# A change to a kernel

A Trainium2 kernel in raw Bass. Each change is traced through the code before it is run; then its result is given, and at the end why.

## The inputs

From the reference program:

~~~python
kernel_name = 'mk_adj_ffn_d2_adj_r2_dc3b48'
~~~

The reference program's inputs, by name, type and shape:

~~~text
x: float32 [32, 256, 128]
adj: float32 [32, 256, 256]
L0_gnn_W_rel: float32 [128, 128]
L0_gnn_b_rel: float32 [128]
L0_gnn_W_root: float32 [128, 128]
L0_gnn_ln_gamma: float32 [128]
L0_gnn_ln_beta: float32 [128]
L0_ffn_Wr: float32 [128, 8]
L0_ffn_br: float32 [8]
L0_ffn_W1: float32 [8, 128, 256]
L0_ffn_b1: float32 [8, 256]
L0_ffn_W2: float32 [8, 256, 128]
L0_ffn_b2: float32 [8, 128]
L0_ffn_gamma: float32 [128]
L0_ffn_beta: float32 [128]
L1_gnn_W_t: float32 [128, 128]
L1_gnn_b_t: float32 [128]
L1_gnn_W_h: float32 [128, 128]
L1_gnn_theta: float32 [128, 128]
L1_ffn_router_w: float32 [8, 128]
L1_ffn_w1: float32 [8, 341, 128]
L1_ffn_w2: float32 [8, 128, 341]
L1_ffn_w3: float32 [8, 341, 128]
~~~

## The kernel

This version passes the check below. Parts that the changes do not touch are left out, as marked.

~~~python
import concourse.bass as bass
from concourse import mybir
from contextlib import ExitStack
P = 128
UNROLL = 4
PEEL = 12
LN_EPS = 1e-5
DEG_EPS = 1e-6
def pipeline(eng, count, lag, step, peel=PEEL):
    whole = count // UNROLL
    for n in range(peel):
        step(n, n % UNROLL)
# ... lines 13 to 17 left out
def live(n, lag, count):
    return not isinstance(n, int) or 0 <= n - lag < count
def reused(eng, done, m, depth, per=1):
    if not isinstance(m, int) or m >= depth:
        eng.wait_ge(done, (m - depth + 1) * per)
def build(nc, x, adj, W_rel, b_rel, W_root, g_gamma, g_beta, Wr, br, W1, b1, W2, b2, f_gamma, f_beta,
# ... lines 24 to 28 left out
    B, S, D = x.shape
    T = S // P
    NT = B * T
    E, _, F = W1.shape
    FC = F // P
    K = 2
# ... lines 35 to 38 left out
    ROW = D + 4
# ... lines 40 to 42 left out
    with ctx:
        def sb(name, shape, dt=F32):
            return ctx.enter_context(nc.sbuf_tensor(name, shape, dt))
        def pb(name, shape):
            return ctx.enter_context(nc.psum_tensor(name, shape, F32))
        def sem(name):
            return ctx.enter_context(nc.semaphore(name))
        def dram(name, shape, dt=F32):
            return nc.dram_tensor(name, shape, dt, kind="Internal").ap()
        adjT_dram = dram("adjT_dram", (B, P, T * S))
        X = sb("X", [P, NT, D])
# ... lines 54 to 60 stand in the diff
        half = sb("half", [P, NT])
        NROW = 2 + 16 + 8
# ... lines 63 to 65 left out
        brel = sb("brel", [P, D])
        ones = sb("ones", [P, P])
# ... lines 68 to 71 left out
        fgam = sb("fgam", [P, D])
        fbet = sb("fbet", [P, D])
        rank_e = sb("rank_e", [P, E])
        wk = sb("wk", [P, B, K])
# ... lines 76 to 80 left out
        oh = sb("oh", [P, B, K, E])
# ... lines 82 to 85 left out
        bt_row = sb("bt_row", [1, D])
        norm = sb("norm", [P, NT])
# ... lines 88 to 94 stand in the diff
        etab_i = sb("etab_i", [1, NG], mybir.dt.int32)
        gidx = sb("gidx", [P, NG])
        tok_id = sb("tok_id", [P, NT])
        pad_row = sb("pad_row", [P, ROW])
        slots_dram = dram("slots_dram", (NG * P, ROW))
        y_dram = dram("y_dram", (K * NT * P, D))
        dispatch_i = sb("dispatch_i", [P, 4, K], mybir.dt.int32)
# ... lines 102 to 107 left out
        W2b = sb("W2b", [P, 4, K, FC, D])
        gT = sb("gT", [P, 2, K, FC, S])
        xb = sb("xb", [P, 4, T, D])
        yb = sb("yb", [P, 4, T, D])
        xbeta = sb("xbeta", [P, 4, T, D])
        AJ = sb("AJ", [P, 4, T, S])
# ... lines 114 to 119 stand in the diff
        xx = sb("xx", [P, 4, T, D])
        hT = sb("hT", [D, 4, S])
        hrel = sb("hrel", [P, 2, T, D + 1])
        cv = sb("cv", [P, 2, T, D])
        mv1 = sb("mv1", [P, 2, T, 2])
        st1 = sb("st1", [P, 2, T, 6])
        q1 = sb("q1", [P, 2, T])
        xp = sb("xp", [P, 2, T, D])
        PS = pb("PS", [P, 8, 512])
        ps = [PS[:, i] for i in range(8)]
        ps_at, ps_cv, ps_z, ps_hr, ps_xp = ps[0:2], ps[2:4], ps[4:6], ps[6], ps[7]
# ... lines 131 to 135 left out
        th = gflat[:, 1024:2048].rearrange("p (a t c) -> p a t c", a=4, t=T)
        dd = wflat[:, 0:512].rearrange("p (a t c) -> p a t c", a=2, t=T)
        oo = wflat[:, 512:1024].rearrange("p (a t c) -> p a t c", a=2, t=T)
        mn = wflat[:, 1024:1536].rearrange("p (a t c) -> p a t c", a=2, t=T)
        ee = wflat[:, 1536:2048].rearrange("p (a t c) -> p a t c", a=2, t=T)
# ... lines 141 to 145 left out
        R = [b2flat[:, SR * (i + 1):SR * (i + 2)].rearrange("p (t e) -> p t e", e=E) for i in range(7)]
# ... lines 147 to 158 left out
        XR = carve(4, ROW)
# ... lines 160 to 167 left out
        slot_i = carve(NT, K).bitcast(mybir.dt.int32)
        v_ = [carve(NT) for _ in range(8)]
        etmp = carve(NG, E)
        cnt = [carve(E) for _ in range(6)]
        cnt_i = carve(E).bitcast(mybir.dt.int32)
        ya = AJ[:].rearrange("p a t s -> p a (t s)")
# ... lines 174 to 185 stand in the diff
        s_cst = sem("s_cst"); rlink = sem("rlink"); r_g = sem("r_g"); r_lg = sem("r_lg"); r_sub = sem("r_sub"); r_exp = sem("r_exp")
# ... lines 187 to 199 stand in the diff
        pad_out = sem("pad_out"); p_held = sem("p_held"); d_pad = sem("d_pad")
        d_row = sem("d_row"); d_sc = [sem(f"d_sc{i}") for i in range(4)]
# ... lines 202 to 213 stand in the diff
        @block.sync
        def _(sp):
            sp.dma_start(rows[0:1, :], g_gamma.rearrange("(a c) -> a c", a=1)).then_inc(s_row, 16)
            sp.dma_start(rows[1:2, :], g_beta.rearrange("(a c) -> a c", a=1)).then_inc(s_row, 16)
            sp.dma_start(rows[2:18, :], b1.rearrange("e (f c) -> (e f) c", c=D)).then_inc(s_row, 16)
# ... lines 219 to 225 stand in the diff
                    if isinstance(n, int) and n == 1:
                        sp.dma_start(Wr_sb[:], Wr).then_inc(s_cst, 16)
# ... lines 228 to 230 left out
                        sp.dma_start(br_b[:], br.rearrange("(a c) -> a c", a=1).to_broadcast([P, E])).then_inc(s_cst, 16)
                        sp.dma_start(b2_sb[:], b2).then_inc(s_cst, 16)
                        sp.dma_start(fgam[:], f_gamma.rearrange("(a c) -> a c", a=1).to_broadcast([P, D])).then_inc(s_cst, 16)
                        sp.dma_start(fbet[:], f_beta.rearrange("(a c) -> a c", a=1).to_broadcast([P, D])).then_inc(s_cst, 16)
                    if isinstance(n, int) and n == 0:
                        sp.dma_start(Wg[:, 0], W_rel).then_inc(s_wg, 16)
                        sp.dma_start(Wg[:, 1], W_root).then_inc(s_wg, 16)
                        sp.dma_start(brel[:], b_rel.rearrange("(a c) -> a c", a=1).to_broadcast([P, D])).then_inc(s_wg, 16)
# ... lines 239 to 242 left out
            sp.dma_start(b2b[:].rearrange("p b c -> p (b c)"), b2w_dram.rearrange("b c -> (b c)").unsqueeze(0).to_broadcast([P, B * D])).then_inc(r_b2b, 16)
# ... lines 244 to 258 left out
            def load_raw(n, u):
# ... lines 260 to 262 left out
                one = bass.ds(n, 1)
# ... lines 264 to 286 left out
        def _(gp):
            gp.memset(ident[:], 0.0).then_inc(s_ones, 1)
            gp.memset(half[:], -0.5).then_inc(s_ones, 1)
            gp.memset(hrel[:, :, :, D:D + 1], 1.0).then_inc(s_ones, 1)
            gp.memset(ones[:], 1.0).then_inc(s_ones, 1)
# ... lines 292 to 300 left out
            gp.iota(tok_id[:], pattern=[[P, NT]], base=0, channel_multiplier=1, allow_small_or_imprecise_dtypes=True).then_inc(pad_out, 1)
            gp.affine_select(out=tri[:], in_=ones[:], compare_op=ALU.is_gt, fill=0.0, base=0,
                             pattern=[[1, P]], channel_multiplier=-1).then_inc(pad_out, 1)
            gp.affine_select(out=ident[:], in_=ident[:], compare_op=ALU.not_equal, fill=1.0, base=0,
# ... lines 305 to 321 stand in the diff
            gp.wait_ge(s_cst, 80)
            gp.wait_ge(r_b2b, 16)
            def ffn0(n, u):
                if live(n, 0, B):
                    gp.wait_ge(f_xn, n + 1)
                    gp.tensor_tensor(xb[:, u], xb[:, u], b2b[:, bass.ds(n, 1), :].to_broadcast([P, T, D]), ALU.add).then_inc(f_xb, 1)
                    reused(gp, x2_rdy, n, 4)
# ... lines 329 to 345 stand in the diff
                    gp.wait_ge(p_held, before)
                gp.wait_ge(done, value)
                gp.tensor_tensor(padd[:, 0:1], padd[:, 1:2], padd[:, 1:2], ALU.add).then_inc(p_held, 1)
            gp.wait_ge(d_pad, 16)
            def dispatch(n, u):
                held(d_row, n + 1, n)
                for k in range(K):
                    gp.indirect_dma_start(slots_dram, bass.IndirectOffsetOnAxis(ap=dispatch_i[:, u, k:k + 1].bitcast(mybir.dt.uint32), axis=0),
                                          XR[:, u], None).then_inc(d_sc[u], 16)
            pipeline(gp, NT, 0, dispatch, peel=4)
            def give(n, u):
                m = n - N_SC
                if live(n, N_SC, NG):
# ... lines 359 to 361 left out
                    gp.indirect_dma_start(y_dram, bass.IndirectOffsetOnAxis(ap=scatter_i[:, v:v + 1].bitcast(mybir.dt.uint32), axis=0),
                                          YS[:, v], None, bounds_check=K * NT * P - 1, oob_is_err=False).then_inc(e_sc[v], 16)
            pipeline(gp, NG, N_SC, give)
        @block.scalar
        def _(act):
# ... lines 367 to 369 left out
            def step(n, u):
                m = n - L_XPT
# ... lines 372 to 377 stand in the diff
                    act.wait_ge(z_ps, m + 1)
                    reused(act, cv_ps, m, 4)
                    act.activation(hT[:, v], ps_z[v % 2][:, 0:S], ACT.Identity, scale=cols[:, 0:1], bias=cols[:, 1:2]).then_inc(hT_rdy, 1)
                m = n - L_AT
                if live(n, L_AT, B):
                    v = (u - L_AT) % 4
                    act.wait_ge(at_ps, m + 1)
                    reused(act, cv_ps, m, 4)
# ... lines 386 to 391 stand in the diff
                    act.wait_ge(hr_ps, m + 1)
                    reused(act, cv_ps, m, 2)
# ... lines 394 to 401 left out
            act.dma_start(slots_dram.rearrange("(g p) c -> p g c", p=P), pad_row[:].unsqueeze(1).to_broadcast([P, NG, ROW])).then_inc(d_pad, 16)
# ... lines 403 to 408 left out
            act.wait_ge(r_b2, 1)
# ... lines 410 to 416 stand in the diff
                        for c in range(FC):
                            act.activation(gT[:, u % 2, k, c], ps[(u % 2) * K + k][:, c * S:(c + 1) * S], ACT.Gelu,
                                           bias=b1s[:, bass.ds(n, 1), k, c:c + 1].rearrange("p b c -> p (b c)")).then_inc(f_g, 1)
# ... lines 420 to 422 left out
            def gnn1(n, u):
                m = n - M_Z3T
                if live(n, M_Z3T, B):
                    act.wait_ge(c_z3t, m + 1)
                    reused(act, c_lgp, m, 2)
                    act.activation(xp[:, (u - M_Z3T) % 2].rearrange("p t c -> p (t c)"), ps[1][:, 0:S], ACT.Copy).then_inc(c_x3T, 1)
                m = n - M_ZT
                if live(n, M_ZT, B):
# ... lines 431 to 443 stand in the diff
                    act.activation(het[:, v], pp[:, :, D:2 * D], ACT.Copy)
                    act.activation(th[:, v], pp[:, :, 2 * D:3 * D], ACT.Tanh, scale=0.5).then_inc(c_pr, 1)
                m = n - M_O
                if live(n, M_O, B):
                    act.wait_ge(c_mn, m + 1)
                    reused(act, x3_rdy, m, 2)
                    act.activation(ee[:, (u - M_O) % 2], mn[:, (u - M_O) % 2], ACT.Exp).then_inc(c_exp, 1)
# ... lines 451 to 453 left out
            def turned(n, u):
# ... lines 455 to 459 left out
                act.activation(w2T[0:HL, e, HC - 1], ps[5][0:HL, (HC - 1) * D:HC * D].unsqueeze(1), ACT.Copy).then_inc(wp_sb, 1)
            pipeline(act, E, 0, turned, peel=4)
            def ffn1(n, u):
                m = n - N_Y
                if live(n, N_Y, NG):
# ... lines 465 to 469 left out
                    act.activation(YS[:, v], ps[6 + v % 2][:, 0:D], ACT.Copy, scale=gate[:, bass.ds(m, 1)]).then_inc(e_ys, 1)
                m = n - N_HT
                if live(n, N_HT, NG):
# ... lines 473 to 475 left out
                    act.activation(hhT[:, v % 2].rearrange("p c s -> p (c s)"), ps[5][:, 0:HC * P], ACT.Copy).then_inc(e_hT, 1)
                m = n - N_H
                if live(n, N_H, NG):
                    v = (u - N_H) % 4
                    act.wait_ge(e_h, m + 1)
                    reused(act, e_hh, m, 2)
# ... lines 482 to 488 stand in the diff
                act.wait_ge(o_out[u], 16 * (NT // 16))
        @block.vector
        def _(dve):
            def held(done, value):
                dve.wait_ge(done, value)
# ... lines 494 to 551 stand in the diff
            links = [0]
# ... lines 553 to 566 left out
            def softmax(src, dst, nth):
                link(dve.tensor_reduce(rv[0][:], src, AX.X, ALU.max))
                dve.tensor_tensor(rt[1], src, over_e(rv[0][:]), ALU.subtract).then_inc(r_sub, 1)
# ... lines 570 to 592 left out
            dve.tensor_tensor(rv[4][:], rv[3][:], rv[2][:], ALU.subtract).then_inc(r_sub, 1)
# ... lines 594 to 603 left out
            link(dve.tensor_tensor(rt[5][0:E], rt[4][0:E], ident[0:E, 0:E].unsqueeze(1).to_broadcast([E, B, E]), ALU.mult))
            dve.tensor_reduce(wd8[:], rt[5][0:E], AX.X, ALU.add).then_inc(r_wd8, 1)
            b1c = cols[:, 2:18].rearrange("p (e c) -> p c e", c=FC)
            for k in range(K):
                for c in range(FC):
                    link(dve.tensor_tensor(rt[6], oh[:, :, k], over_b(b1c[:, c]), ALU.mult))
# ... lines 610 to 709 stand in the diff
                    dve.tensor_scalar(lgt[:, bass.ds(m * T, T)], ps[7][:, 0:T * E].rearrange("p (t e) -> p t e", e=E), 1.0, None, ALU.mult).then_inc(c_lg, 1)
# ... lines 711 to 723 left out
            dve.tensor_tensor(R[0], lgt, oe(v_[0]), ALU.subtract).then_inc(q_sub, 1)
# ... lines 725 to 770 left out
            for k in range(K):
                qlink_(dve.tensor_tensor(R[6], R[5], hot[k], ALU.mult))
                qlink_(dve.tensor_reduce(v_[k], R[6], AX.X, ALU.add))
                qlink_(dve.tensor_copy(col(slot_i, k), v_[k]))
            dve.memset(hold[:], 0.0).then_inc(q_done, 1)
            def rows_out(n, u):
# ... lines 777 to 783 stand in the diff
            qlinks[0] += 1
            pipeline(dve, NT, 0, rows_out, peel=4)
            def ffn1(n, u):
                m = n - N_XT
                if live(n, N_XT, NG):
# ... lines 789 to 791 left out
                    dve.tensor_copy(xsT[:, v % 2], ps[0][:, 0:P]).then_inc(e_xT, 1)
                    dve.tensor_scalar(isk1[:, v], XS[:, v, D + 2:D + 3], etab[:, bass.ds(m, 1)], None, ALU.is_equal).then_inc(e_is, 1)
                m = n - N_MUL
                if live(n, N_MUL, NG):
# ... lines 796 to 798 left out
                    dve.tensor_tensor(hh[:, v % 2, 0:H], ps[3 + v % 2][:, 0:H], sg[:, v % 2], ALU.mult).then_inc(e_hh, 1)
                m = n - N_XT
                if live(n, N_XT, NG):
# ... lines 802 to 804 left out
                    dve.scalar_tensor_tensor(dest[:, bass.ds(m, 1)], isk1[:, v], -float(NT * P), XS[:, v, D + 3:D + 4], ALU.mult, ALU.add).then_inc(e_gate, 1)
# ... lines 806 to 810 left out
                    dve.tensor_scalar(scatter_i[:, v:v + 1], dest[:, bass.ds(m, 1)], 1.0, None, ALU.mult).then_inc(e_dest, 1)
# ... lines 812 to 819 stand in the diff
        def _(pe):
# ... lines 821 to 825 left out
            def step(n, u):
                m = n - L_XPT
                if live(n, L_XPT, B):
                    v = (u - L_XPT) % 4
                    pe.wait_ge(xp_rdy, m + 1)
# ... lines 831 to 833 left out
                    last.then_inc(xp_ps, 1)
# ... lines 835 to 873 left out
            pe.matmul(ps[0][:, 0:B * E], one_S[:], rt[0].rearrange("p b e -> p (b e)"), start=True, stop=True).then_inc(r_lg, 1)
            pe.wait_ge(r_wd8, 1)
            pe.matmul(ps[1][0:B, 0:D], wd8[:], b2_sb[:], start=True, stop=True).then_inc(r_b2, 1)
            pe.wait_ge(r_b2w, 1)
            pe.wait_ge(cv_read, B)
            def ffn0(n, u):
                if live(n, 0, B):
                    pe.wait_ge(w_in[u], (n - u) * 16 + 64)
                    reused(pe, f_g, n, 2, per=K * FC)
                    for k in range(K):
                        for c in range(FC):
                            last = pe.matmul(ps[(u % 2) * K + k][:, c * S:(c + 1) * S], W1b[:, u, k, c * P:(c + 1) * P], X0T[:, bass.ds(n * S, S)], start=True, stop=True)
                        last.then_inc(f_h, 1)
                m = n - L_Y
# ... lines 888 to 894 stand in the diff
                            for c in range(FC):
                                last = pe.matmul(ps[4 + v % 2][:, at:at + D], gT[:, v % 2, k, c, t * P:(t + 1) * P], W2b[:, v, k, c], start=(c == 0), stop=(c == FC - 1))
# ... lines 897 to 903 stand in the diff
                    v = (u - M_LG) % 4
                    pe.wait_ge(c_x3T, m + 1)
                    reused(pe, c_lg, m, 1)
                    for t in range(T):
                        last = pe.matmul(ps[7][:, t * E:(t + 1) * E], xp[:, v % 2, t], cols[:, 18:26], start=True, stop=True)
                    last.then_inc(c_lgp, 1)
                m = n - M_Z3T
                if live(n, M_Z3T, B):
                    v = (u - M_Z3T) % 4
                    pe.wait_ge(c_z3, m + 1)
                    reused(pe, c_x3T, m, 1)
                    for t in range(T):
                        last = pe.transpose(ps[1][:, t * P:(t + 1) * P], x0[:, v % 2, t], ident[:])
                    last.then_inc(c_z3t, 1)
                m = n - M_HOM
                if live(n, M_HOM, B):
# ... lines 920 to 926 stand in the diff
                    last.then_inc(c_hom, 1)
                m = n - M_ZT
                if live(n, M_ZT, B):
                    v = (u - M_ZT) % 4
                    pe.wait_ge(c_z, m + 1)
# ... lines 932 to 934 left out
                    last.then_inc(c_zt, 1)
# ... lines 936 to 1016 left out
~~~

## The check

Each version is built for the chip and then run in the instruction-level simulator with its race detector on. The run must end, and the outputs must be finite and agree with the reference within bounds. A version can fail by a data race, a semaphore race, a deadlock, NaN or inf, wrong values, a read of memory that it has not written, or a refusal by the build. The simulator fills memory that was never written with NaN and refuses most reads of bytes that still belong to an earlier tile.

## Change 1, to the kernel above

~~~diff
--- before.py
+++ after.py
@@ -54,7 +54,7 @@
         X0T = sb("X0T", [D, B * S])
         tok_sum = sb("tok_sum", [D, B])
         deg = sb("deg", [P, NT])
-        mean1 = sb("mean1", [P, NT])
+        bias1 = sb("bias1", [P, NT])
         rstd1 = sb("rstd1", [P, NT])
         ident = sb("ident", [P, P])
         hold = sb("hold", [1, 1])
@@ -88,7 +88,7 @@
         w1T = sb("w1T", [D, E, H])
         w3T = sb("w3T", [D, E, H])
         w2T = sb("w2T", [P, E, HC, D])
-        mean3 = sb("mean3", [P, NT])
+        bias3 = sb("bias3", [P, NT])
         rstd3 = sb("rstd3", [P, NT])
         tri = sb("tri", [P, P])
         etab = sb("etab", [P, NG])
@@ -114,6 +114,10 @@
         AT = sb("AT", [P, 4, T, S])
         mv = sb("mv", [P, 4, T, 2])
         st = sb("st", [P, 2, T, 6])
+        nm = sb("nm", [P, 4, T])
+        nb = sb("nb", [P, 4, T])
+        ab = sb("ab", [P, 4, 2, T])
+        nm1 = sb("nm1", [P, 2, T])
         q = sb("q", [P, 4, 2, T])
         x0 = sb("x0", [P, 2, T, D])
         z = sb("z", [P, 2, T, D])
@@ -174,12 +178,14 @@
         ybb = AT[:].rearrange("p a t s -> p a (t s)")
         def tokens(t, m):
             return t[:, bass.ds(m * T, T), :]
+        def tile(t, m):
+            return t[:, bass.ds(m, 1), :].rearrange("p o c -> p (o c)")
         s_id = sem("s_id"); s_ones = sem("s_ones"); s_row = sem("s_row"); s_wg = sem("s_wg"); s_colp = sem("s_colp"); s_col = sem("s_col")
         x_in = [sem(f"x_in{i}") for i in range(4)]
         adj_in = [sem(f"adj_in{i}") for i in range(4)]
         at_ps = sem("at_ps"); at_sb = sem("at_sb"); at_out = [sem(f"at_out{i}") for i in range(4)]
         stat = sem("stat"); pow0 = sem("pow0"); q_rdy = sem("q_rdy")
-        x0_rdy = sem("x0_rdy"); z_rdy = sem("z_rdy"); xx_rdy = sem("xx_rdy")
+        ab_a = sem("ab_a"); nb1 = sem("nb1"); f_nb = sem("f_nb"); c_nb = sem("c_nb"); c_nb3 = sem("c_nb3"); z_rdy = sem("z_rdy"); xx_rdy = sem("xx_rdy")
         z_ps = sem("z_ps"); hT_rdy = sem("hT_rdy"); hr_ps = sem("hr_ps"); hr_rdy = sem("hr_rdy")
         cv_ps = sem("cv_ps"); cv_bias = sem("cv_bias"); cv_read = sem("cv_read"); x1_rdy = sem("x1_rdy"); stat1 = sem("stat1"); q1_rdy = sem("q1_rdy"); pow1 = sem("pow1")
         xp_rdy = sem("xp_rdy"); xp_ps = sem("xp_ps"); xp_sb = sem("xp_sb")
@@ -187,13 +193,13 @@
         r_wd8 = sem("r_wd8"); r_b2 = sem("r_b2"); r_b2w = sem("r_b2w"); r_b2d = sem("r_b2d"); r_b2b = sem("r_b2b"); r_done = sem("r_done"); r_eidx = sem("r_eidx")
         w_in = [sem(f"w_in{i}") for i in range(4)]
         f_h = sem("f_h"); f_g = sem("f_g"); f_y = sem("f_y"); f_xn = sem("f_xn"); f_xb = sem("f_xb"); f_xbeta = sem("f_xbeta")
-        f_acc = sem("f_acc"); f_sum = sem("f_sum"); f_st = sem("f_st"); f_q = sem("f_q"); f_pow = sem("f_pow"); f_n = sem("f_n"); f_gm = sem("f_gm"); x2_rdy = sem("x2_rdy")
+        f_sum = sem("f_sum"); f_st = sem("f_st"); f_q = sem("f_q"); f_pow = sem("f_pow"); f_n = sem("f_n"); f_gm = sem("f_gm"); x2_rdy = sem("x2_rdy")
         s_wc = sem("s_wc"); c_deg = sem("c_deg"); c_norm = sem("c_norm")
         ws_in = [sem(f"ws_in{i}") for i in range(4)]
         wp_ps = sem("wp_ps"); wp_sb = sem("wp_sb")
         at_in = [sem(f"at_in{i}") for i in range(4)]
         c_st = sem("c_st"); c_q = sem("c_q"); c_pow = sem("c_pow"); c_z = sem("c_z"); c_zt = sem("c_zt"); c_xT = sem("c_xT"); c_p = sem("c_p")
-        c_f1 = sem("c_f1"); c_pr = sem("c_pr"); c_hom = sem("c_hom"); c_d = sem("c_d"); c_gd = sem("c_gd"); c_o = sem("c_o"); c_mn = sem("c_mn"); c_exp = sem("c_exp")
+        c_f1 = sem("c_f1"); c_pr = sem("c_pr"); c_hom = sem("c_hom"); c_o = sem("c_o"); c_mn = sem("c_mn"); c_exp = sem("c_exp")
         c_t2 = sem("c_t2"); x3_rdy = sem("x3_rdy"); c_st3 = sem("c_st3"); c_q3 = sem("c_q3"); c_pow3 = sem("c_pow3"); c_z3 = sem("c_z3"); c_z3t = sem("c_z3t"); c_x3T = sem("c_x3T")
         c_lgp = sem("c_lgp"); c_lg = sem("c_lg")
         qlink = sem("qlink"); q_sub = sem("q_sub"); q_exp = sem("q_exp"); q_M = sem("q_M"); q_rank = sem("q_rank"); q_read = sem("q_read"); q_done = sem("q_done")
@@ -202,12 +208,11 @@
         e_in = [sem(f"e_in{i}") for i in range(4)]
         e_xt = sem("e_xt"); e_xT = sem("e_xT"); e_is = sem("e_is"); e_gate = sem("e_gate"); e_dest = sem("e_dest"); e_h = sem("e_h"); e_silu = sem("e_silu"); e_hh = sem("e_hh")
         e_ht = sem("e_ht"); e_hT = sem("e_hT"); e_y = sem("e_y"); e_ys = sem("e_ys"); e_sc = [sem(f"e_sc{i}") for i in range(4)]
-        o_in = [sem(f"o_in{i}") for i in range(4)]; o_a = sem("o_a"); o_b = sem("o_b"); o_out = [sem(f"o_out{i}") for i in range(4)]
-        s_out = sem("s_out")
+        o_in = [sem(f"o_in{i}") for i in range(4)]; o_b = sem("o_b"); o_out = [sem(f"o_out{i}") for i in range(4)]
         block = ctx.enter_context(nc.Block())
         L_Z, L_ZT, L_AT, L_HREL, L_CONV, L_X1, L_XP, L_XPT = 1, 2, 3, 3, 4, 5, 6, 7
         LAG1 = L_XPT
-        L_Y, L_SUM, L_X2 = 1, 2, 3
+        L_Y, L_SUM, L_N, L_X2 = 1, 2, 3, 4
         LAG3 = L_X2
         M_Z, M_ZT, M_P, M_HOM, M_O, M_X3, M_Z3, M_Z3T, M_LG = 1, 2, 3, 4, 5, 6, 7, 8, 9
         N_XT, N_H, N_MUL, N_HT, N_Y, N_SC = 1, 2, 3, 4, 5, 6
@@ -219,7 +224,7 @@
             sp.dma_start(rows[18:26, :], router_w).then_inc(s_row, 16)
             def load(n, u):
                 if live(n, 0, B):
-                    reused(sp, q_rdy, n, 4, per=2)
+                    reused(sp, q_rdy, n, 4, per=3)
                     sp.dma_start(tokens(X, n), x[bass.ds(n, 1)].rearrange("o (t p) c -> p (o t) c", p=P)).then_inc(x_in[u], 16)
                     reused(sp, at_ps, n, 4)
                     sp.dma_start(AJ[:, u], adj[bass.ds(n, 1)].rearrange("o (t p) j -> p (o t) j", p=P)).then_inc(adj_in[u], 16)
@@ -305,17 +310,18 @@
                              pattern=[[-1, P]], channel_multiplier=1).then_inc(s_id, 1)
             def step(n, u):
                 if live(n, 0, B):
-                    gp.wait_ge(q_rdy, (n + 1) * 2)
+                    gp.wait_ge(q_rdy, (n + 1) * 3)
                     gp.tensor_tensor(q[:, u], q[:, u], half[:, 0:4].rearrange("p (a t) -> p a t", a=2), ALU.pow).then_inc(pow0, 1)
-                m = n - L_Z
-                if live(n, L_Z, B):
-                    gp.wait_ge(x0_rdy, m + 1)
-                    reused(gp, x1_rdy, m, 4)
-                    gp.tensor_tensor(xx[:, (u - 1) % 4], tokens(X, m), x0[:, (u - 1) % 2], ALU.add).then_inc(xx_rdy, 1)
+                    reused(gp, xx_rdy, n, 4)
+                    gp.wait_ge(pow0, n + 1)
+                    gp.tensor_tensor(ab[:, u, 0], q[:, u, 0], ones[:, 0:T], ALU.add)
+                    gp.tensor_tensor(ab[:, u, 1], q[:, u, 0], nm[:, u], ALU.mult).then_inc(ab_a, 1)
                 m = n - L_X1
                 if live(n, L_X1, B):
-                    gp.wait_ge(q1_rdy, m + 1)
+                    gp.wait_ge(q1_rdy, (m + 1) * 2)
                     gp.tensor_tensor(rstd1[:, bass.ds(m * T, T)], q1[:, (u - L_X1) % 2], half[:, 0:T], ALU.pow).then_inc(pow1, 1)
+                    gp.wait_ge(pow1, m + 1)
+                    gp.tensor_tensor(bias1[:, bass.ds(m * T, T)], rstd1[:, bass.ds(m * T, T)], nm1[:, (u - L_X1) % 2], ALU.mult).then_inc(nb1, 1)
             pipeline(gp, B, LAG1, step)
             gp.wait_ge(c_deg, 1)
             gp.tensor_tensor(norm[:], norm[:], half[:], ALU.pow).then_inc(c_norm, 1)
@@ -329,17 +335,25 @@
                     gp.tensor_tensor(xbeta[:, u], tokens(X, n), fbet[:].unsqueeze(1).to_broadcast([P, T, D]), ALU.add).then_inc(f_xbeta, 1)
                 m = n - L_SUM
                 if live(n, L_SUM, B):
-                    gp.wait_ge(f_q, m + 1)
-                    gp.tensor_tensor(q[:, (u - L_SUM) % 4, 0], q[:, (u - L_SUM) % 4, 0], half[:, 0:T], ALU.pow).then_inc(f_pow, 1)
+                    gp.wait_ge(f_q, (m + 1) * 2)
+                    v = (u - L_SUM) % 4
+                    gp.tensor_tensor(q[:, v, 0], q[:, v, 0], half[:, 0:T], ALU.pow).then_inc(f_pow, 1)
+                    gp.wait_ge(f_pow, m + 1)
+                    gp.tensor_tensor(nb[:, v], q[:, v, 0], nm[:, v], ALU.mult).then_inc(f_nb, 1)
             pipeline(gp, B, LAG3, ffn0)
             def gnn1(n, u):
                 if live(n, 0, B):
-                    gp.wait_ge(c_q, n + 1)
+                    gp.wait_ge(c_q, (n + 1) * 2)
                     gp.tensor_tensor(q[:, u, 0], q[:, u, 0], half[:, 0:T], ALU.pow).then_inc(c_pow, 1)
+                    reused(gp, c_z, n, 4)
+                    gp.wait_ge(c_pow, n + 1)
+                    gp.tensor_tensor(nb[:, u], q[:, u, 0], nm[:, u], ALU.mult).then_inc(c_nb, 1)
                 m = n - M_X3
                 if live(n, M_X3, B):
-                    gp.wait_ge(c_q3, m + 1)
+                    gp.wait_ge(c_q3, (m + 1) * 2)
                     gp.tensor_tensor(rstd3[:, bass.ds(m * T, T)], q1[:, (u - M_X3) % 2], half[:, 0:T], ALU.pow).then_inc(c_pow3, 1)
+                    gp.wait_ge(c_pow3, m + 1)
+                    gp.tensor_tensor(bias3[:, bass.ds(m * T, T)], rstd3[:, bass.ds(m * T, T)], nm1[:, (u - M_X3) % 2], ALU.mult).then_inc(c_nb3, 1)
             pipeline(gp, B, M_LG, gnn1, peel=16)
             def held(done, value, before):
                 if not isinstance(before, int) or before > 0:
@@ -372,6 +386,14 @@
                 if live(n, L_XPT, B):
                     act.wait_ge(xp_ps, m + 1)
                     act.activation(X0T[:, bass.ds(m * S, S)], ps_xp[:, 0:S], ACT.Identity, accum_out=tok_sum[:, bass.ds(m, 1)]).then_inc(xp_sb, 1)
+                m = n - L_XP
+                if live(n, L_XP, B):
+                    v = (u - L_XP) % 4
+                    act.wait_ge(nb1, m + 1)
+                    reused(act, xp_ps, m, 2)
+                    for t in range(T):
+                        last = act.activation(xp[:, v % 2, t], tile(X, m * T + t), ACT.Identity, scale=rstd1[:, bass.ds(m * T + t, 1)], bias=bias1[:, bass.ds(m * T + t, 1)])
+                    last.then_inc(xp_rdy, 1)
                 m = n - L_ZT
                 if live(n, L_ZT, B):
                     v = (u - L_ZT) % 4
@@ -386,6 +408,14 @@
                     if not isinstance(m, int) or m >= 4:
                         act.wait_ge(at_out[v], (m - v) * 4)
                     act.activation(AT[:, v], ps_at[v % 2][:].rearrange("p (t i) -> p t i", t=T), ACT.Copy).then_inc(at_sb, 1)
+                m = n - L_ZT
+                if live(n, L_ZT, B):
+                    v = (u - L_ZT) % 4
+                    act.wait_ge(ab_a, m + 1)
+                    reused(act, x1_rdy, m, 4)
+                    for t in range(T):
+                        last = act.activation(xx[:, v, t], tile(X, m * T + t), ACT.Identity, scale=ab[:, v, 0, t:t + 1], bias=ab[:, v, 1, t:t + 1])
+                    last.then_inc(xx_rdy, 1)
                 m = n - L_HREL
                 if live(n, L_HREL, B):
                     v = (u - L_HREL) % 4
@@ -410,7 +440,18 @@
             act.activation(b2w[:], ps[1][0:B, 0:D], ACT.Copy).then_inc(r_b2w, 1)
             act.wait_ge(r_done, 1)
             def ffn0(n, u):
+                m = n - L_N
+                if live(n, L_N, B):
+                    v = (u - L_N) % 4
+                    act.wait_ge(f_nb, m + 1)
+                    for t in range(T):
+                        last = act.activation(yb[:, v, t], yb[:, v, t], ACT.Identity, scale=q[:, v, 0, t:t + 1], bias=nb[:, v, t:t + 1])
+                    last.then_inc(f_n, 1)
                 if live(n, 0, B):
+                    reused(act, f_sum, n, 4, per=2)
+                    for t in range(T):
+                        last = act.activation(xb[:, u, t], tile(X, n * T + t), ACT.Identity, scale=rstd1[:, bass.ds(n * T + t, 1)], bias=bias1[:, bass.ds(n * T + t, 1)])
+                    last.then_inc(f_xn, 1)
                     reused(act, f_y, n, 2)
                     for k in range(K):
                         act.wait_ge(f_h, n * K + k + 1)
@@ -431,13 +472,29 @@
                     act.wait_ge(c_zt, m + 1)
                     reused(act, c_p, m, 2)
                     act.activation(hT[:, (u - M_ZT) % 2], ps[0][:, 0:S], ACT.Copy).then_inc(c_xT, 1)
+                m = n - M_Z3
+                if live(n, M_Z3, B):
+                    v = (u - M_Z3) % 4
+                    act.wait_ge(c_nb3, m + 1)
+                    reused(act, c_z3t, m, 2)
+                    for t in range(T):
+                        last = act.activation(x0[:, v % 2, t], tile(X, m * T + t), ACT.Identity, scale=rstd3[:, bass.ds(m * T + t, 1)], bias=bias3[:, bass.ds(m * T + t, 1)])
+                    last.then_inc(c_z3, 1)
+                m = n - M_Z
+                if live(n, M_Z, B):
+                    v = (u - M_Z) % 4
+                    act.wait_ge(c_nb, m + 1)
+                    reused(act, c_zt, m, 2)
+                    for t in range(T):
+                        last = act.activation(z[:, v % 2, t], tile(X, m * T + t), ACT.Identity, scale=q[:, v, 0, t:t + 1], bias=nb[:, v, t:t + 1])
+                    last.then_inc(c_z, 1)
                 m = n - M_P
                 if live(n, M_P, B):
                     v = (u - M_P) % 4
                     pp = PS[:, 2 + 2 * (v % 2):4 + 2 * (v % 2)]
                     act.wait_ge(c_p, m + 1)
                     reused(act, c_hom, m, 2)
-                    reused(act, c_o, m, 4)
+                    reused(act, c_o, m, 4, per=3)
                     for t in range(T):
                         last = act.activation(hrel[:, v % 2, t, 0:D], pp[:, t, 0:D], ACT.Copy, scale=norm[:, bass.ds(m * T + t, 1)])
                     last.then_inc(c_f1, 1)
@@ -482,7 +539,7 @@
                     act.activation(sg[:, v % 2], ps[1 + v % 2][:, 0:H], ACT.Silu).then_inc(e_silu, 1)
             pipeline(act, NG, N_SC, ffn1)
             def store(n, u):
-                act.wait_ge(o_b, n + 1)
+                act.wait_ge(o_b, n * 2 + 2)
                 act.dma_start(out[bass.ds(n * 2, 2)].rearrange("b (t p) c -> p (b t) c", p=P), ya[:, u].rearrange("p (t c) -> p t c", c=D)).then_inc(o_out[u], 16)
             pipeline(act, NT // 4, 0, store, peel=4)
             for u in range(4):
@@ -494,58 +551,58 @@
                 dve.memset(hold[:], 0.0)
             dve.wait_ge(s_ones, 6)
             dve.wait_ge(s_wg, 48)
+            def var_of(v):
+                return v[:, :, 1:2].rearrange("p t o -> p (t o)")
+            def mean_of(v):
+                return v[:, :, 0:1].rearrange("p t o -> p (t o)")
             def step(n, u):
-                if live(n, 0, B):
+                m = n - L_X1
+                new, old = live(n, 0, B), live(n, L_X1, B)
+                v = (u - L_X1) % 4
+                pc = ps_cv[v % 2].rearrange("p (t c) -> p t c", t=T)
+                if old:
+                    dve.wait_ge(cv_ps, m + 1)
+                    dve.tensor_tensor(cv[:, v % 2], pc[:, :, 0:D], brel[:].unsqueeze(1).to_broadcast([P, T, D]), ALU.add).then_inc(cv_bias, 1)
+                if new:
                     held(x_in[u], (n - u) * 4 + 16)
                     for t in range(T):
-                        dve.bn_stats(st[:, u % 2, t], X[:, bass.ds(n * T + t, 1), :].rearrange("p o c -> p (o c)")).then_inc(stat, 1)
-                    held(stat, n * 2 * T + T)
-                    for t in range(T):
-                        dve.bn_aggr(mv[:, u, t], st[:, u % 2, t]).then_inc(stat, 1)
-                    dve.wait_ge(stat, (n + 1) * 2 * T)
-                    var = mv[:, u, :, 1:2].rearrange("p t o -> p (t o)")
-                    dve.tensor_scalar(q[:, u, 0], var, LN_EPS, None, ALU.add).then_inc(q_rdy, 1)
-                    dve.tensor_scalar(q[:, u, 1], var, 1.0 + LN_EPS, LN_EPS * LN_EPS, ALU.mult, ALU.add).then_inc(q_rdy, 1)
-                m = n - L_Z
-                if live(n, L_Z, B):
-                    v = (u - 1) % 4
-                    dve.wait_ge(pow0, m + 1)
-                    reused(dve, xx_rdy, m, 2)
-                    reused(dve, z_ps, m, 2)
-                    for t in range(T):
-                        xt = X[:, bass.ds(m * T + t, 1), :].rearrange("p o c -> p (o c)")
-                        last0 = dve.tensor_scalar(x0[:, v % 2, t], xt, mv[:, v, t, 0:1], q[:, v, 0, t:t + 1], ALU.subtract, ALU.mult)
-                        lastz = dve.tensor_scalar(z[:, v % 2, t], xt, mv[:, v, t, 0:1], q[:, v, 1, t:t + 1], ALU.subtract, ALU.mult)
-                    last0.then_inc(x0_rdy, 1)
-                    lastz.then_inc(z_rdy, 1)
-                m = n - L_X1
-                if live(n, L_X1, B):
-                    v = (u - L_X1) % 4
-                    dve.wait_ge(cv_ps, m + 1)
-                    pc = ps_cv[v % 2][:].rearrange("p (t c) -> p t c", t=T)
-                    dve.tensor_tensor(cv[:, v % 2], pc[:, :, 0:D], brel[:].unsqueeze(1).to_broadcast([P, T, D]), ALU.add).then_inc(cv_bias, 1)
+                        dve.bn_stats(st[:, u % 2, t], tile(X, n * T + t)).then_inc(stat, 1)
+                if old:
                     dve.wait_ge(cv_bias, m + 1)
                     dve.wait_ge(xx_rdy, m + 1)
                     dve.scalar_tensor_tensor(tokens(X, m), cv[:, v % 2], 0.0, xx[:, v], ALU.max, ALU.add).then_inc(x1_rdy, 1)
+                if new:
+                    held(stat, n * 2 * T + T)
+                    for t in range(T):
+                        dve.bn_aggr(mv[:, u, t], st[:, u % 2, t]).then_inc(stat, 1)
+                if old:
                     dve.wait_ge(x1_rdy, m + 1)
                     dve.tensor_scalar(deg[:, bass.ds(m * T, T)], pc[:, :, D:D + 1].rearrange("p t o -> p (t o)"), 1.0, None, ALU.mult).then_inc(cv_read, 1)
                     for t in range(T):
-                        dve.bn_stats(st1[:, v % 2, t], X[:, bass.ds(m * T + t, 1), :].rearrange("p o c -> p (o c)")).then_inc(stat1, 1)
+                        dve.bn_stats(st1[:, v % 2, t], tile(X, m * T + t)).then_inc(stat1, 1)
+                if new:
+                    reused(dve, ab_a, n, 4)
+                    dve.wait_ge(stat, (n + 1) * 2 * T)
+                    dve.tensor_scalar(nm[:, u], mean_of(mv[:, u]), -1.0, None, ALU.mult).then_inc(q_rdy, 1)
+                    dve.tensor_scalar(q[:, u, 0], var_of(mv[:, u]), LN_EPS, None, ALU.add).then_inc(q_rdy, 1)
+                    dve.tensor_scalar(q[:, u, 1], var_of(mv[:, u]), 1.0 + LN_EPS, LN_EPS * LN_EPS, ALU.mult, ALU.add).then_inc(q_rdy, 1)
+                if old:
                     held(stat1, m * 2 * T + T)
                     for t in range(T):
                         dve.bn_aggr(mv1[:, v % 2, t], st1[:, v % 2, t]).then_inc(stat1, 1)
+                k = n - L_Z
+                if live(n, L_Z, B):
+                    w = (u - L_Z) % 4
+                    dve.wait_ge(pow0, k + 1)
+                    reused(dve, z_ps, k, 2)
+                    for t in range(T):
+                        last = dve.tensor_scalar(z[:, w % 2, t], tile(X, k * T + t), mv[:, w, t, 0:1], q[:, w, 1, t:t + 1], ALU.subtract, ALU.mult)
+                    last.then_inc(z_rdy, 1)
+                if old:
+                    reused(dve, nb1, m, 2)
                     dve.wait_ge(stat1, (m + 1) * 2 * T)
-                    dve.tensor_copy(mean1[:, bass.ds(m * T, T)], mv1[:, v % 2, :, 0:1].rearrange("p t o -> p (t o)"))
-                    dve.tensor_scalar(q1[:, v % 2], mv1[:, v % 2, :, 1:2].rearrange("p t o -> p (t o)"), LN_EPS, None, ALU.add).then_inc(q1_rdy, 1)
-                m = n - L_XP
-                if live(n, L_XP, B):
-                    v = (u - L_XP) % 4
-                    dve.wait_ge(pow1, m + 1)
-                    reused(dve, xp_ps, m, 2)
-                    for t in range(T):
-                        last = dve.tensor_scalar(xp[:, v % 2, t], X[:, bass.ds(m * T + t, 1), :].rearrange("p o c -> p (o c)"),
-                                                 mv1[:, v % 2, t, 0:1], rstd1[:, bass.ds(m * T + t, 1)], ALU.subtract, ALU.mult)
-                    last.then_inc(xp_rdy, 1)
+                    dve.tensor_scalar(nm1[:, v % 2], mean_of(mv1[:, v % 2]), -1.0, None, ALU.mult).then_inc(q1_rdy, 1)
+                    dve.tensor_scalar(q1[:, v % 2], var_of(mv1[:, v % 2]), LN_EPS, None, ALU.add).then_inc(q1_rdy, 1)
             pipeline(dve, B, LAG1, step)
             dve.wait_ge(cv_read, B)
             dve.tensor_scalar(norm[:], deg[:], DEG_EPS, None, ALU.add).then_inc(c_deg, 1)
@@ -610,100 +667,88 @@
                     link(dve.tensor_reduce(b1s[:, :, k, c:c + 1].rearrange("p b c -> p (b c)"), rt[6], AX.X, ALU.add))
             dve.memset(hold[:], 0.0).then_inc(r_done, 1)
             def ffn0(n, u):
-                if live(n, 0, B):
-                    reused(dve, f_sum, n, 4)
-                    for t in range(T):
-                        last = dve.tensor_scalar(xb[:, u, t], X[:, bass.ds(n * T + t, 1), :].rearrange("p o c -> p (o c)"),
-                                                 mean1[:, bass.ds(n * T + t, 1)], rstd1[:, bass.ds(n * T + t, 1)], ALU.subtract, ALU.mult)
-                    last.then_inc(f_xn, 1)
-                m = n - L_SUM
-                if live(n, L_SUM, B):
-                    v = (u - L_SUM) % 4
+                m, k = n - L_SUM, n - L_X2
+                new, old = live(n, L_SUM, B), live(n, L_X2, B)
+                v, w = (u - L_SUM) % 4, (u - L_X2) % 4
+                py = ps[4 + v % 2].rearrange("p (k t c) -> p k t c", k=K, t=T)
+                if new:
                     dve.wait_ge(f_xb, m + 1)
                     dve.wait_ge(f_y, m + 1)
-                    py = ps[4 + v % 2][:].rearrange("p (k t c) -> p k t c", k=K, t=T)
-                    dve.scalar_tensor_tensor(yb[:, v], py[:, 0], wk[:, bass.ds(m, 1), 0:1].rearrange("p b k -> p (b k)"), xb[:, v], ALU.mult, ALU.add).then_inc(f_acc, 1)
-                    dve.wait_ge(f_acc, m + 1)
+                    dve.scalar_tensor_tensor(yb[:, v], py[:, 0], wk[:, bass.ds(m, 1), 0:1].rearrange("p b k -> p (b k)"), xb[:, v], ALU.mult, ALU.add).then_inc(f_sum, 1)
+                if old:
+                    dve.wait_ge(f_n, k + 1)
+                    dve.tensor_tensor(yb[:, w], yb[:, w], fgam[:].unsqueeze(1).to_broadcast([P, T, D]), ALU.mult).then_inc(f_gm, 1)
+                if new:
+                    dve.wait_ge(f_sum, m * 2 + 1)
                     dve.scalar_tensor_tensor(yb[:, v], py[:, 1], wk[:, bass.ds(m, 1), 1:2].rearrange("p b k -> p (b k)"), yb[:, v], ALU.mult, ALU.add).then_inc(f_sum, 1)
-                    held(f_sum, m + 1)
+                if old:
+                    dve.wait_ge(f_gm, k + 1)
+                    dve.wait_ge(f_xbeta, k + 1)
+                    dve.tensor_tensor(tokens(X, k), yb[:, w], xbeta[:, w], ALU.add).then_inc(x2_rdy, 1)
+                if new:
+                    held(f_sum, m * 2 + 2)
                     for t in range(T):
                         dve.bn_stats(st[:, v % 2, t], yb[:, v, t]).then_inc(f_st, 1)
                     held(f_st, m * 2 * T + T)
                     for t in range(T):
                         dve.bn_aggr(mv[:, v, t], st[:, v % 2, t]).then_inc(f_st, 1)
                     dve.wait_ge(f_st, (m + 1) * 2 * T)
-                    dve.tensor_scalar(q[:, v, 0], mv[:, v, :, 1:2].rearrange("p t o -> p (t o)"), LN_EPS, None, ALU.add).then_inc(f_q, 1)
-                m = n - L_X2
-                if live(n, L_X2, B):
-                    v = (u - L_X2) % 4
-                    dve.wait_ge(f_pow, m + 1)
-                    for t in range(T):
-                        last = dve.tensor_scalar(yb[:, v, t], yb[:, v, t], mv[:, v, t, 0:1], q[:, v, 0, t:t + 1], ALU.subtract, ALU.mult)
-                    last.then_inc(f_n, 1)
-                    dve.wait_ge(f_n, m + 1)
-                    dve.tensor_tensor(yb[:, v], yb[:, v], fgam[:].unsqueeze(1).to_broadcast([P, T, D]), ALU.mult).then_inc(f_gm, 1)
-                    dve.wait_ge(f_gm, m + 1)
-                    dve.wait_ge(f_xbeta, m + 1)
-                    dve.tensor_tensor(tokens(X, m), yb[:, v], xbeta[:, v], ALU.add).then_inc(x2_rdy, 1)
+                    dve.tensor_scalar(nm[:, v], mean_of(mv[:, v]), -1.0, None, ALU.mult).then_inc(f_q, 1)
+                    dve.tensor_scalar(q[:, v, 0], var_of(mv[:, v]), LN_EPS, None, ALU.add).then_inc(f_q, 1)
             pipeline(dve, B, LAG3, ffn0)
             dve.wait_ge(f_y, B)
             dve.wait_ge(f_xb, B)
             def gnn1(n, u):
-                if live(n, 0, B):
-                    for t in range(T):
-                        dve.bn_stats(st[:, u % 2, t], X[:, bass.ds(n * T + t, 1), :].rearrange("p o c -> p (o c)")).then_inc(c_st, 1)
-                    held(c_st, n * 2 * T + T)
-                    for t in range(T):
-                        dve.bn_aggr(mv[:, u, t], st[:, u % 2, t]).then_inc(c_st, 1)
-                    dve.wait_ge(c_st, (n + 1) * 2 * T)
-                    dve.tensor_scalar(q[:, u, 0], mv[:, u, :, 1:2].rearrange("p t o -> p (t o)"), LN_EPS, None, ALU.add).then_inc(c_q, 1)
-                m = n - M_Z
-                if live(n, M_Z, B):
-                    v = (u - M_Z) % 4
-                    dve.wait_ge(c_pow, m + 1)
-                    reused(dve, c_zt, m, 2)
-                    for t in range(T):
-                        last = dve.tensor_scalar(z[:, v % 2, t], X[:, bass.ds(m * T + t, 1), :].rearrange("p o c -> p (o c)"), mv[:, v, t, 0:1], q[:, v, 0, t:t + 1], ALU.subtract, ALU.mult)
-                    last.then_inc(c_z, 1)
-                m = n - M_O
-                if live(n, M_O, B):
-                    v = (u - M_O) % 4
+                m, k = n - M_O, n - M_X3
+                new, mid, old = live(n, 0, B), live(n, M_O, B), live(n, M_X3, B)
+                v, w = (u - M_O) % 4, (u - M_X3) % 4
+                if new:
+                    for t in range(T):
+                        dve.bn_stats(st[:, u % 2, t], tile(X, n * T + t)).then_inc(c_st, 1)
+                if mid:
                     dve.wait_ge(c_hom, m + 1)
                     dve.wait_ge(c_pr, m + 1)
                     for t in range(T):
                         last = dve.scalar_tensor_tensor(dd[:, v % 2, t], ps[6][:, t * D:(t + 1) * D], norm[:, bass.ds(m * T + t, 1)], het[:, v, t], ALU.mult, ALU.subtract)
-                    last.then_inc(c_d, 1)
-                    dve.wait_ge(c_d, m + 1)
-                    dve.scalar_tensor_tensor(dd[:, v % 2], th[:, v], 1.0, dd[:, v % 2], ALU.add, ALU.mult).then_inc(c_gd, 1)
-                    dve.wait_ge(c_gd, m + 1)
+                    last.then_inc(c_o, 1)
+                if new:
+                    held(c_st, n * 2 * T + T)
+                    for t in range(T):
+                        dve.bn_aggr(mv[:, u, t], st[:, u % 2, t]).then_inc(c_st, 1)
+                if old:
+                    dve.wait_ge(c_exp, k + 1)
+                    dve.wait_ge(c_t2, k + 1)
+                    dve.scalar_tensor_tensor(tokens(X, k), ee[:, w % 2], -1.0, tokens(X, k), ALU.add, ALU.add).then_inc(x3_rdy, 1)
+                if mid:
+                    dve.wait_ge(c_o, m * 3 + 1)
+                    dve.scalar_tensor_tensor(dd[:, v % 2], th[:, v], 1.0, dd[:, v % 2], ALU.add, ALU.mult).then_inc(c_o, 1)
+                if new:
+                    reused(dve, c_z, n, 4)
+                    dve.wait_ge(c_st, (n + 1) * 2 * T)
+                    dve.tensor_scalar(nm[:, u], mean_of(mv[:, u]), -1.0, None, ALU.mult).then_inc(c_q, 1)
+                    dve.tensor_scalar(q[:, u, 0], var_of(mv[:, u]), LN_EPS, None, ALU.add).then_inc(c_q, 1)
+                if mid:
+                    dve.wait_ge(c_o, m * 3 + 2)
                     dve.scalar_tensor_tensor(oo[:, v % 2], dd[:, v % 2], 0.5, het[:, v], ALU.mult, ALU.add).then_inc(c_o, 1)
-                    dve.wait_ge(c_o, m + 1)
+                if old:
+                    held(x3_rdy, k + 1)
+                    for t in range(T):
+                        dve.bn_stats(st1[:, w % 2, t], tile(X, k * T + t)).then_inc(c_st3, 1)
+                if mid:
+                    dve.wait_ge(c_o, m * 3 + 3)
                     reused(dve, c_exp, m, 2)
                     dve.tensor_scalar(mn[:, v % 2], oo[:, v % 2], 0.0, None, ALU.min).then_inc(c_mn, 1)
+                if old:
+                    held(c_st3, k * 2 * T + T)
+                    for t in range(T):
+                        dve.bn_aggr(mv1[:, w % 2, t], st1[:, w % 2, t]).then_inc(c_st3, 1)
+                if mid:
                     dve.scalar_tensor_tensor(tokens(X, m), oo[:, v % 2], 0.0, tokens(X, m), ALU.max, ALU.add).then_inc(c_t2, 1)
-                m = n - M_X3
-                if live(n, M_X3, B):
-                    v = (u - M_X3) % 4
-                    dve.wait_ge(c_exp, m + 1)
-                    dve.wait_ge(c_t2, m + 1)
-                    dve.scalar_tensor_tensor(tokens(X, m), ee[:, v % 2], -1.0, tokens(X, m), ALU.add, ALU.add).then_inc(x3_rdy, 1)
-                    held(x3_rdy, m + 1)
-                    for t in range(T):
-                        dve.bn_stats(st1[:, v % 2, t], X[:, bass.ds(m * T + t, 1), :].rearrange("p o c -> p (o c)")).then_inc(c_st3, 1)
-                    held(c_st3, m * 2 * T + T)
-                    for t in range(T):
-                        dve.bn_aggr(mv1[:, v % 2, t], st1[:, v % 2, t]).then_inc(c_st3, 1)
-                    dve.wait_ge(c_st3, (m + 1) * 2 * T)
-                    dve.tensor_scalar(q1[:, v % 2], mv1[:, v % 2, :, 1:2].rearrange("p t o -> p (t o)"), LN_EPS, None, ALU.add).then_inc(c_q3, 1)
-                    dve.tensor_copy(mean3[:, bass.ds(m * T, T)], mv1[:, v % 2, :, 0:1].rearrange("p t o -> p (t o)"))
-                m = n - M_Z3
-                if live(n, M_Z3, B):
-                    v = (u - M_Z3) % 4
-                    dve.wait_ge(c_pow3, m + 1)
-                    reused(dve, c_z3t, m, 2)
-                    for t in range(T):
-                        last = dve.tensor_scalar(x0[:, v % 2, t], X[:, bass.ds(m * T + t, 1), :].rearrange("p o c -> p (o c)"), mv1[:, v % 2, t, 0:1], rstd3[:, bass.ds(m * T + t, 1)], ALU.subtract, ALU.mult)
-                    last.then_inc(c_z3, 1)
+                if old:
+                    reused(dve, c_nb3, k, 2)
+                    dve.wait_ge(c_st3, (k + 1) * 2 * T)
+                    dve.tensor_scalar(nm1[:, w % 2], mean_of(mv1[:, w % 2]), -1.0, None, ALU.mult).then_inc(c_q3, 1)
+                    dve.tensor_scalar(q1[:, w % 2], var_of(mv1[:, w % 2]), LN_EPS, None, ALU.add).then_inc(c_q3, 1)
                 m = n - M_LG
                 if live(n, M_LG, B):
                     dve.wait_ge(c_lgp, m + 1)
@@ -777,7 +822,7 @@
                 if not isinstance(n, int) or n >= 4:
                     dve.wait_ge(d_sc[u], (n - u) * 4 * K)
                 one = bass.ds(n, 1)
-                dve.tensor_scalar(XR[:, u, 0:D], X[:, one, :].rearrange("p o c -> p (o c)"), mean3[:, one], rstd3[:, one], ALU.subtract, ALU.mult)
+                dve.tensor_scalar(XR[:, u, 0:D], tile(X, n), rstd3[:, one], bias3[:, one], ALU.mult, ALU.add)
                 dve.tensor_scalar(XR[:, u, D:ROW], pay[:, one].rearrange("p o c -> p (o c)"), 1.0, None, ALU.mult)
                 dve.tensor_copy(dispatch_i[:, u], slot_i[:, one].rearrange("p o k -> p (o k)")).then_inc(d_row, 1)
             dve.memset(hh[:, :, H:HC * P], 0.0).then_inc(qlink, 1)
@@ -812,8 +857,8 @@
             pipeline(dve, NG, N_SC, ffn1)
             def last_sum(n, u):
                 dve.wait_ge(o_in[u], (n - u) * 8 + 32)
-                dve.tensor_tensor(ybb[:, u], ybb[:, u], ya[:, u], ALU.add).then_inc(o_a, 1)
-                dve.wait_ge(o_a, n + 1)
+                dve.tensor_tensor(ybb[:, u], ybb[:, u], ya[:, u], ALU.add).then_inc(o_b, 1)
+                dve.wait_ge(o_b, n * 2 + 1)
                 dve.tensor_tensor(ya[:, u], ybb[:, u], X[:, bass.ds(n * 4, 4), :].rearrange("p t c -> p (t c)"), ALU.add).then_inc(o_b, 1)
             pipeline(dve, NT // 4, 0, last_sum, peel=4)
         @block.tensor
@@ -888,7 +933,7 @@
                 if live(n, L_Y, B):
                     v = (u - L_Y) % 4
                     pe.wait_ge(f_g, (m + 1) * K * FC)
-                    reused(pe, f_sum, m, 2)
+                    reused(pe, f_sum, m, 2, per=2)
                     for k in range(K):
                         for t in range(T):
                             at = (k * T + t) * D
@@ -897,7 +942,7 @@
                     last.then_inc(f_y, 1)
             pipeline(pe, B, LAG3, ffn0)
             pe.wait_ge(s_wc, 64)
-            pe.wait_ge(f_sum, B)
+            pe.wait_ge(f_sum, B * 2)
             def gnn1(n, u):
                 m = n - M_LG
                 if live(n, M_LG, B):
@@ -920,7 +965,7 @@
                     v = (u - M_HOM) % 4
                     pe.wait_ge(at_in[v], (m - v) * 4 + 16)
                     pe.wait_ge(c_f1, m + 1)
-                    reused(pe, c_o, m, 1)
+                    reused(pe, c_o, m, 1, per=3)
                     for t in range(T):
                         for j in range(T):
                             last = pe.matmul(ps[6][:, t * D:(t + 1) * D], AT[:, v, j, t * P:(t + 1) * P], hrel[:, v % 2, j, 0:D], start=(j == 0), stop=(j == T - 1))
~~~

### Trace

1. Hunks in order.
- mean1 and mean3 are renamed bias1 and bias3.
- New SBUF: `nm`, `nb`, `ab`, `nm1`, with 32+32+64+16 bytes per partition at T=2. New helper `tile`.
- Semaphores added: ab_a, nb1, f_nb, c_nb, c_nb3. Removed: x0_rdy, f_acc, c_d, c_gd, o_a, s_out.
- L_N=3, L_X2=4, so LAG3=4.
- sync: q_rdy per=3.
- GpSimd: writes ab, bias1, nb, bias3; its xx add is gone.
- ScalarE: takes xp, xx, xb, the yb normalisation, z (third phase) and x0.
- VectorE: `step`, `ffn0` and `gnn1` are interleaved. f_sum counts 2 per item, c_o 3, q_rdy 3, and q1_rdy, f_q, c_q, c_q3 2 each.
- rows_out uses mult/add. o_b counts 2. TensorE waits are rescaled.

2. Arithmetic. nm = -mean, ab0 = r+1, ab1 = -mean·r, so ScalarE gives x(1+r) - mean·r = x + (x-mean)r, the old xx. The other biases are -mean·rstd under scale rstd, and rows_out does `ALU.mult, ALU.add` with rstd3 and bias3. The Trainium skill's ScalarE page gives `func(scale * in + bias)` with per-partition pointers for both, so the operands are legal. All GpSimd operands are in SBUF. Values agree.

3. First phase, ab and nm. VectorE increments q_rdy three times per n; GpSimd waits `(n + 1) * 3`: 3, 6, and 39 at n=12. Pow follows, then `gp.wait_ge(pow0, n + 1)`, so ab reads finished q. Does nm[u] get overwritten early at n=4? `reused(dve, ab_a, n, 4)` waits 1, the ab of n=0. Is ab[u] overwritten early? GpSimd waits xx_rdy 1 at n=4. The first ab add has no increment; ab_a rides on the second. Each Q7 core takes its own partitions in order and completion joins all eight, so ab_a covers both.

4. xx and X. ScalarE reads X after ab_a, which follows VectorE's x_in wait through q_rdy. x1 overwrites tokens(X, m) only after `dve.wait_ge(xx_rdy, m + 1)`. xx slot reuse waits x1_rdy m-3. The removed `reused(dve, xx_rdy, m, 2)` protected x0, which this phase no longer writes. z keeps its z_ps wait.

5. nm1, q1, rstd1, bias1. At m=2 VectorE waits nb1 ≥ 1, so GpSimd has finished slot 0. GpSimd waits q1_rdy (m+1)*2, then pow1 before reading rstd1. ScalarE xp waits nb1 m+1 and xp_ps m-1, the two waits VectorE formerly needed. st1 statistics still follow `dve.wait_ge(x1_rdy, m + 1)`.

6. Can the first phase deadlock? At trip n ScalarE needs nb1 for n-6 (GpSimd trip n-1), xp_ps for n-7 (TensorE trip n, fed by ScalarE trip n-1), z_ps for n-2 (TensorE trip n, fed by VectorE trip n-1) and ab_a for n-2. VectorE trip n needs xx of n-5 (ScalarE trip n-3), conv of n-5 (TensorE trip n-1) and pow0 of n-1 (GpSimd trip n-1). Every dependence falls on an earlier trip, or earlier in the same trip, so no cycle.

7. ffn0 counts. For m, the first sum makes f_sum 2m+1 and the second 2m+2. VectorE waits exactly those. TensorE waits (m-1)*2 before reusing bank 4+v%2, after both reads of m-2. ScalarE's xb waits (n-3)*2: at n=4 that is 2, past the only xb read of n=0. One engine raises f_sum, in program order, so no count is ambiguous.

8. ffn0 slots. Nothing named reused guards nm or q here; is that a race? At trip n VectorE does m=n-2 and k=n-4, and waits f_n k+1 before writing nm for m. f_n follows f_nb, so item m-2 is finished and m-4 too. GpSimd's nb write follows f_q, hence the same f_n. In the drain k continues to B-1, so gnn1 starts after f_n B. ScalarE's yb scaling waits f_nb, which follows the bn_stats reads through f_st. x2 overwrites X only after f_xbeta; GpSimd issues that after f_xn, ScalarE's last X read.

9. ffn0 entry and cycle. ScalarE's xb write, formerly VectorE's, follows `act.wait_ge(r_done, 1)`, so VectorE scratch use is over. rstd1 and bias1 are covered by nb1 up to B. ScalarE trip n needs f_nb of n-3 (GpSimd trip n-1); GpSimd trip n-1 needs x2 of n-5 (VectorE trip n-1), which needs f_n of n-5 (ScalarE trip n-2). It unwinds, with LAG3=4 draining item B-1 at trip B+3.

10. gnn1 counts. c_o goes 3m+1, 3m+2, 3m+3 with matching VectorE waits. TensorE waits 3m before writing bank 6 for m; ScalarE waits (m-3)*3 before reusing het/th, past the third read of m-4. nm and q reuse wait c_z n-3, and nb waits the same on GpSimd. c_z follows c_nb, so both readers are covered. nm1/q1 wait c_nb3 k-1.

11. gnn1 cycle. TensorE trip n's M_HOM needs the third c_o of n-5 from VectorE trip n. VectorE trip n first needs c_hom of n-5 (TensorE trip n-1), c_exp of n-6 (ScalarE trip n-1) and c_z of n-4. ScalarE trip n-1 needs c_zt, c_p and c_z3t from TensorE trip n-1 and c_mn from VectorE trip n-1. That chain descends, so a hang is not found. z slots wait c_zt, x0 slots wait c_z3t.

12. Does VectorE read bias3 unsynchronised in rows_out? The printed waits give c_lgp B ← c_x3T ← c_z3t ← c_z3 ← ScalarE's c_nb3 wait. That chain covers the write.

13. Last phase: o_b is 2n+1 then 2n+2; VectorE waits 2n+1 and the store 2n+2. The sync lines that reload ya and ybb (244-286) are left out, so any o_b use there cannot be checked. Five semaphores replace six; 144 bytes of growth is small.

14. Weighing: no printed line leaves a hazard, wrong count or cycle. The riskiest access is the unguarded nm/q rewrite in ffn0, closed by `dve.wait_ge(f_n, k + 1)`. What remains is the unseen lines. The forecast is a pass.

Verdict before the run: it passes the check (chance of passing: 86 in 100).

### Result

The version passed the check.

## Why change 1 passed

A near version failed with a data race:

~~~text
RaceCondition: Single-core race (core 0)
WRITE(nm1) without proper synchronization with prior op READ(nm1) which is Pool instruction #169, but this WRITE is only synchronized with Pool instructions through #165.
Prior Instruction I-1279 :  PL TensorTensor out=[dt.float32@bias1_set:R[Pool_tmp_1280][[64, 128], [1, 2]]] in=[dt.float32@rstd1_set:R[Pool_tmp_1276][[64, 128], [1, 2]], dt.float32@nm1_set:[[4, 128], [1, 2]]] op=AluOpType.mult  update:S[nb1]++1
[cut]
~~~

From that version to this one:

~~~diff
--- before.py
+++ after.py
@@ -600,4 +600,5 @@
                     last.then_inc(z_rdy, 1)
                 if old:
+                    reused(dve, nb1, m, 2)
                     dve.wait_ge(stat1, (m + 1) * 2 * T)
                     dve.tensor_scalar(nm1[:, v % 2], mean_of(mv1[:, v % 2]), -1.0, None, ALU.mult).then_inc(q1_rdy, 1)
@@ -745,4 +746,5 @@
                     dve.scalar_tensor_tensor(tokens(X, m), oo[:, v % 2], 0.0, tokens(X, m), ALU.max, ALU.add).then_inc(c_t2, 1)
                 if old:
+                    reused(dve, c_nb3, k, 2)
                     dve.wait_ge(c_st3, (k + 1) * 2 * T)
                     dve.tensor_scalar(nm1[:, w % 2], mean_of(mv1[:, w % 2]), -1.0, None, ALU.mult).then_inc(c_q3, 1)
~~~

The easiest place to break is `nm1`, two slots deep, written by VectorE and read by GpSimd in the `bias1` multiply. Moving the `xp` block to ScalarE took VectorE's `dve.wait_ge(pow1, m + 1)` with it. That wait had shown GpSimd done with q1; nm1 did not exist then. Now `reused(dve, nb1, m, 2)` waits nb1 ≥ m-1, so item m-2's multiply has completed before its slot is rewritten.

The near version lacks that wait. The message names the multiply (#169) as the unsynchronised reader of nm1 and says VectorE was synchronised only through #165. While n <= B, `dve.wait_ge(pow0, k + 1)` happens to cover item m-2. The message's row step of 64 means NT = 64, so with T = 2 B is 32. Likely pair: #165 is trip 31's pow0, the last, and #169 its bias1 for item 26; the write is item 28 at trip 33, where no pow0 wait remains.

`reused(dve, c_nb3, k, 2)` guards the third phase; its absence alone was not run. Message and code supply the rule: an engine that rewrites a slot read by another engine must be synchronized with that engine's last read of it.

On a chip. No chip run of this version is shown, and a pass in the simulator leaves that open.

The trace in hindsight. The forecast was right. Step 5 decided it: "At m=2 VectorE waits nb1 ≥ 1", the line the near version lacked; step 10 gave its third-phase twin. It did not see that pow0 covers the slot through trip B, the first of the drain. Step 5, "the two waits VectorE formerly needed", is false: VectorE waited pow1 m+1, and nb1 is new. Step 7, "the only xb read of n=0", is false: GpSimd's in-place add reads xb too, ordered before by f_xb. Step 14, "riskiest access is the unguarded nm/q rewrite", is false against the near run, which raced on nm1. Steps 6 and 13 leaned on left-out TensorE and sync lines; the pass settles those doubts in the simulator.

To carry over. When a consumer moves to another engine, list the waits that leave with it and check each small ring still written by the old engine, in the drain trips as well, where a wait that covered it by chance stops.
